# A change to a kernel

A Trainium2 kernel in raw Bass. Each change is traced through the code before it is run; then its result is given, and at the end why.

## The inputs

From the reference program:

~~~python
kernel_name = 'mk_vit_tower_d1_tok_img1024_r4_d50052'
~~~

The reference program's inputs, by name, type and shape:

~~~text
x: float32 [16, 256, 256, 1]
L0_tok_Wa: float32 [1024, 1]
L0_tok_ba: float32 [1]
L0_tok_Wd1: float32 [3072, 3]
L0_tok_bd1: float32 [3]
L0_tok_Wd2: float32 [12288, 3]
L0_tok_bd2: float32 [3]
L0_tok_Wd3: float32 [49152, 3]
L0_tok_bd3: float32 [3]
L0_attn_Wq: float32 [256, 256]
L0_attn_bq: float32 [256]
L0_attn_Wk: float32 [256, 256]
L0_attn_bk: float32 [256]
L0_attn_Wv: float32 [256, 256]
L0_attn_bv: float32 [256]
L0_ffn_w1: float32 [1024, 256]
L0_ffn_b1: float32 [1024]
L0_ffn_w2: float32 [256, 1024]
L0_ffn_b2: float32 [256]
~~~

## The kernel

This version passes the check below. Parts that the changes do not touch are left out, as marked.

~~~python
from contextlib import ExitStack
import numpy as np
import concourse.bass as bass
from concourse import mybir
ALU = mybir.AluOpType
ACT = mybir.ActivationFunctionType
AX_X = mybir.AxisListType.X
F32 = mybir.dt.float32
BF16 = mybir.dt.bfloat16
FP16 = mybir.dt.float16
FP8 = mybir.dt.float8e4
I32 = mybir.dt.int32
P = 128
IMAGES = 16
PAIRS = IMAGES // 2
TOK = 256
E = 256
HEADS = 16
HD = E // HEADS
W = 64
HID = 4 * E
EPS = 1e-5
BIG = 3.0e38
PARTS = ((0, 0), (0, 1), (0, 2), (1, 0), (1, 1), (2, 0))
KROWS = HD * len(PARTS)
VW = HD + 1
XC = 8 * 128
D1, D2, D3, DA = 0, 768, 960, 1008
OFF = dict(load_h=-6, ln1_stats=-4, ln1_rstd=-3, ln1_norm=-2, n1_hi=-2, n1_lo=-1, tr1=0, qt=1, q_rest=3, q_mid=4,
           q_low=5, put_q=6, kt=3, k_rest=5, k_mid=6, k_low=7, put_k=8, get0=8, get1=12, sa=12, v=12, v_again=13, max0=16, mt0=18,
           max1=20, mt1=22, load_res=22, sb=20, pv=21, ae0=25, ae1=29, res=30, ln2_stats=31, ln2_rstd=32, ln2_norm=33,
           n2_hi=34, n2_lo=35, tr2=36, up0=37, up1=38, up2=39, up3=40, down=42, out_add=45, store=46)
TOFF = dict(x_load=-28, wave_cols=-23, wave_rows=-22, wave_2=-21, wave_3=-20, dot0=-21, dot1=-21, dot2=-18, dots_2=-18,
            dots_3=-17, sums=-17, logits=-16, expo=-15, gates=-15, scale_deep=-14, scale_1=-13, merge_3=-13, merge_2=-12,
            merge_lo=-11, merge_hi=-10, merge_even=-9, merge_odd=-8, h_store=-7)
FIRST_SLOT = min(TOFF.values())
FIRST_ROUND, LAST_ROUND = 3, 6
LAST_SLOT = 8 * (IMAGES - 1) + max(OFF.values())
W_GROUPS = (dict(max=-7, scale=-6, split=-5, matrices=(0, 3)), dict(max=9, scale=10, split=11, matrices=(3, 4)))
ONES_ROW = 11
GENERAL = ((0, 0, "up3", 0), (0, 1, "tr1", 1), (1, 1, "qt", 0), (2, 0, "down", 1), (3, 0, "kt", 0), (4, 0, "tr2", 1),
           (4, 1, "v", 0), (5, 0, "up0", 1), (6, 0, "up1", 0), (7, 0, "up2", 1))
BANK = {name: bank for _, _, name, bank in GENERAL}
HI_LO = ((0, 0), (0, 1), (1, 0))
N_SCALE = 2.0 ** 11
W_TOP = 2.0 ** 14
W_LEAST = 2.0 ** -100
class Image:
    def __init__(self, r, c):
        self.r, self.c = r, c
        self.par = c % 2
        self.static = isinstance(r, int)
    def count(self, per, add=0):
        k = per * self.c + add
        return k if self.static else self.r * (2 * per) + k
    def half(self, per, add=0):
        k = per * (self.c // 2) + add
        return k if self.static else self.r * per + k
    def past(self, n):
        return not self.static or self.c >= n
    def back(self, n):
        return Image(self.r, self.c - n)
class Slot:
    def __init__(self, r, s):
        self.r, self.s = r, s
        self.static = isinstance(r, int)
    def image(self, off):
        c, rest = divmod(self.s - off, 8)
        if rest or (self.static and not 0 <= c < IMAGES):
            return None
        return Image(self.r, c)
    def stage(self, name):
        return self.image(OFF[name])
    def heads(self, name):
        for j in range(8):
            i = self.image(OFF[name] + j)
            if i is not None:
                yield i, j
    def pair(self, name):
        k, rest = divmod(self.s - TOFF[name], 16)
        if rest or (self.static and not 0 <= k < PAIRS):
            return None
        return Pair(self.r, k)
class Pair:
    def __init__(self, r, k):
        self.r, self.k = r, k
        self.static = isinstance(r, int)
    def count(self, per, add=0):
        k = per * self.k + add
        return k if self.static else self.r * per + k
    def index(self):
        return self.k if self.static else self.r + self.k
    def past(self, n):
        return not self.static or self.k >= n
def run_slots(engine, body):
    for s in range(FIRST_SLOT, 16 * FIRST_ROUND):
        body(Slot(0, s))
    with engine.Fori(FIRST_ROUND, LAST_ROUND) as r:
        for s in range(16):
            body(Slot(r, s))
    for s in range(16 * LAST_ROUND, LAST_SLOT + 1):
        body(Slot(0, s))
def build(nc, x, wqkv, w1, w2, wtok, small, rows, consts, out):
    h_dram = nc.dram_tensor("h_dram", [IMAGES, TOK, E], F32, kind="Internal").ap()
    qk_dram = nc.dram_tensor("qk_dram", [2, 2, 3, E, TOK], BF16, kind="Internal").ap()
    with ExitStack() as ctx:
        def sb(name, shape, dt=F32):
            return ctx.enter_context(nc.sbuf_tensor(name, shape, dt))
        def ps(name, shape):
            return ctx.enter_context(nc.psum_tensor(name, shape, F32))
        def sem(name):
            return ctx.enter_context(nc.semaphore(name))
        wqkv_sb = sb("wqkv_sb", [P, 3, 2, E])
        w1_sb = sb("w1_sb", [P, 2, HID])
        wqkv_16 = sb("wqkv_16", [P, 2, 3, 2, E], FP16)
        w1_16 = sb("w1_16", [P, 2, 2, HID], FP16)
        w_abs = sb("w_abs", [P, 2, 4])
        w_top = sb("w_top", [4, 4])
        w_diag = sb("w_diag", [4, 2, 4])
        w_scales = sb("w_scales", [P, 2, 4])
        ones4 = sb("ones4", [4, P])
        w_scale = w_scales[:].rearrange("p a m -> p (a m)")
        w2_raw = sb("w2_raw", [P, HID // P, E])
        w2_q = sb("w2_q", [P, HID // P, E], FP8)
        wtok_sb = sb("wtok_sb", [P, 3 * DA + 16])
        small_sb = sb("small_sb", [P, 16])
        rows_sb = sb("rows_sb", [P, 2 * E + 10])
        consts_sb = sb("consts_sb", [P, 2 * P + 20])
        b2_q = sb("b2_q", [P, E], FP16)
        ident_bf = sb("ident_bf", [P, P], BF16)
        ident_16 = sb("ident_16", [P, P], FP16)
        minus_half = sb("minus_half", [P, 2])
        n_scale = sb("n_scale", [P, 2])
        eps = sb("eps", [P, 2])
        ident = consts_sb[:, 0:P]
        same_image = consts_sb[:, P:2 * P]
        logit_scale = consts_sb[:, 2 * P:2 * P + 10]
# ... lines 138 to 140 left out
        bv, b2, logit_bias = rows_sb[:, 0:E], rows_sb[:, E:2 * E], rows_sb[:, 2 * E:2 * E + 10]
# ... lines 142 to 156 left out
        def bands(at, rows_):
            n = rows_ * 16 * rows_
            return [det[:, at + b * n:at + (b + 1) * n].rearrange("p (a b) -> p a b", a=rows_) for b in range(3)]
# ... lines 160 to 170 left out
        stack = [sb(f"stack_{t}", [KROWS + 1, 2, HEADS, TOK], BF16) for t in "qk"]
# ... lines 172 to 188 left out
        n2_16 = sb("n2_16", [P, 2, 2, E], FP16)
        n2t = sb("n2t", [P, 2, 2, TOK], FP16)
        hid_q = sb("hid_q", [P, HID // P, TOK], FP8)
        mlp_q = sb("mlp_q", [P, 2, E], FP16)
        final = sb("final", [P, 2, E])
        ps_a = ps("ps_a", [P, 2, 512])
        ps_b = ps("ps_b", [P, 2, 512])
        ps_o = ps("ps_o", [P, 2, 512])
        ps_g = ps("ps_g", [P, 2, 512])
        row_ps = [ps_o[:, g, 384:512].bitcast(BF16)[0:8, :] for g in range(2)]
        sums_ps = ps_g[:, BANK["up3"], 0:10]
        w_in = sem("w_in")
        tok_w_in = sem("tok_w_in")
        const_in = sem("const_in")
        x_in = sem("x_in")
        h_stored = sem("h_stored")
        h1_in = [sem(f"h1_in{k}") for k in range(2)]
        res_in = [sem(f"res_in{k}") for k in range(2)]
        qk_put = [sem(f"qk_put{k}") for k in range(2)]
        qk_got = [[sem(f"qk_got{g}{k}") for k in range(2)] for g in range(2)]
        row_in = [[sem(f"row_in{g}{k}") for k in range(2)] for g in range(2)]
        stored = sem("stored")
        S = {n: sem(n) for n in (
            "vals_set", "ones_set", "w_ready", "w_abs_in", "w_abs_done", "w_diag_in", "w_scale_done", "w_scale_in", "w_hi", "w_lo",
            "cols_split", "waved", "waved_deep", "dotted", "sums_done", "logits_in", "logits_ok", "expo_done", "scaled", "scaled_deep", "merged",
            "stats1", "rstd1_ready", "n1_ready", "tr1_done", "n1t_ready", "qt_done", "kt_done",
            "q_full", "k_full", "q_high", "k_high", "n1_hi", "n1_lo", "n2_hi", "n2_lo", "scale1", "scale2", "q_rest", "k_rest", "q_mid", "k_mid", "q_low", "k_low",
            "v_done", "vals_in", "vals_ready", "sa_done", "max_done", "neg_max_ready", "mt_done", "row_ready", "ghost_ready",
            "sb_done", "exp_done", "pv_done", "att_half", "h2_ready", "stats2_ready", "rstd2_ready", "n2_ready",
            "tr2_done", "n2t_ready", "up_done", "relu_done", "down_done", "mlp_ready", "final_ready", "pool_step", "eps1", "eps2")}
        emptied = {"tr1": ("n1t_ready", 1, 0), "qt": ("q_full", 1, 0), "kt": ("k_full", 1, 0), "v": ("vals_in", 1, 0),
                   "tr2": ("n2t_ready", 1, 0),
                   "up0": ("relu_done", 4, 0), "up1": ("relu_done", 4, 1), "up2": ("relu_done", 4, 2),
                   "up3": ("relu_done", 4, 3), "down": ("mlp_ready", 1, 0)}
        def wait_bank(pe, slot, stage):
            bank = BANK[stage]
            order = [(s, n) for s, _, n, b in GENERAL if b == bank]
            at = [n for _, n in order].index(stage)
            for back in range(1, 60):
                turn, k = divmod(at - back, len(order))
                s8, name = order[k]
                when = slot.s - slot.s % 8 + 8 * turn + s8
                if slot.static and not 0 <= (when - OFF[name]) // 8 < IMAGES:
                    continue
                sem_name, per, add = emptied[name]
                pe.wait_ge(S[sem_name], Slot(slot.r, when).stage(name).count(per, add + 1))
                return
        def wait_all(engine, *waits):
            ready = [(semaphore, value if isinstance(value, int) else engine.to_reg(value)) for semaphore, value in waits]
            for semaphore, value in ready:
                engine.wait_ge(semaphore, value)
        def wavelet(engine, TT, slot, mine):
            def split_rows(lo, hi, dets, apx):
                TT(apx, lo[:, 0::2, :], lo[:, 1::2, :], ALU.add)
                TT(dets[0], lo[:, 0::2, :], lo[:, 1::2, :], ALU.subtract)
                TT(dets[1], hi[:, 0::2, :], hi[:, 1::2, :], ALU.add)
                return TT(dets[2], hi[:, 0::2, :], hi[:, 1::2, :], ALU.subtract)
            def split_cols(src, lo, hi):
                TT(lo, src[:, :, 0::2], src[:, :, 1::2], ALU.add)
                return TT(hi, src[:, :, 0::2], src[:, :, 1::2], ALU.subtract)
            def merge_rows(a, b, dst):
                TT(dst[:, 0::2, :], a, b, ALU.add)
                TT(dst[:, 1::2, :], a, b, ALU.subtract)
            def merge_cols(lo, hi, dst, op, odd):
                TT(dst[:, :, odd::2], lo, hi, op)
# ... lines 254 to 295 left out
            if (p := slot.pair("merge_even")) is not None and mine(p):
                if p.past(1):
                    engine.wait_ge(h_stored, p.count(64))
                merge_cols(low[:], high[:], merged, ALU.add, 0)
            if (p := slot.pair("merge_odd")) is not None and mine(p):
                merge_cols(low[:], high[:], merged, ALU.subtract, 1)
                engine.drain().then_inc(S["merged"], 1)
        with nc.Block() as block:
            @block.sync
            def _(sp):
                def load_tokens(dst, image, semaphore):
                    src = h_dram[image.c if image.static else image.r * 2 + image.c]
                    sp.dma_start(dst, src.rearrange("(b p) e -> p b e", p=P)).then_inc(semaphore, 16)
                def weights():
                    sp.dma_start(wtok_sb[:], wtok).then_inc(tok_w_in, 16)
                    sp.dma_start(consts_sb[:], consts).then_inc(const_in, 16)
                    sp.dma_start(small_sb[:], small).then_inc(w_in, 16)
                    sp.dma_start(rows_sb[:], rows).then_inc(const_in, 16)
                    sp.dma_start(wqkv_sb[:], wqkv).then_inc(w_in, 16)
                    sp.dma_start(w1_sb[:], w1).then_inc(w_in, 16)
                    sp.dma_start(w2_raw[:], w2).then_inc(w_in, 16)
                def body(slot):
                    for g in range(2):
                        if (i := slot.stage(f"mt{g}")) is not None:
                            sp.wait_ge(S["row_ready"], i.count(2, g + 1))
                            sp.dma_start(stack[0][KROWS:KROWS + 1, i.par, 8 * g:8 * g + 8, :],
                                         neg_max_row[:, g, :]).then_inc(row_in[g][i.par], 16)
                    if (p := slot.pair("h_store")) is not None:
                        sp.wait_ge(S["merged"], p.count(1, 1))
                        for i in range(2):
                            for s in range(2):
                                rows_of = h_dram[p.index() * 2 + i, :, s * P:(s + 1) * P]
                                at = i * W + s * 32
                                sp.dma_start(rows_of.rearrange("(b j) c -> b j c", j=8),
                                             merged[at:at + 32, :, :]).then_inc(h_stored, 16)
                    if (i := slot.stage("load_h")) is not None:
                        wait_all(sp, (h_stored, i.half(64, 64)), *([(S["n1_ready"], i.count(1, -1))] if i.past(2) else []))
                        load_tokens(h1[:, i.par], i, h1_in[i.par])
                    for t, name, ready in ((0, "put_q", "q_low"), (1, "put_k", "k_low")):
                        if (i := slot.stage(name)) is not None:
                            wait_all(sp, (S[ready], i.count(1, 1)),
                                     *([(qk_got[g][i.par], i.half(96)) for g in range(2)] if i.past(2) else []))
                            sp.dma_start(qk_dram[i.par, t].rearrange("s (e p) t -> p s e t", p=P),
                                         parts[t][:]).then_inc(qk_put[i.par], 16)
                    for g in range(2):
                        if (i := slot.stage(f"get{g}")) is not None:
                            wait_all(sp, (qk_put[i.par], i.half(32, 32)),
                                     *([(S["sb_done"], i.count(HEADS, -2 * HEADS + 8 * (g + 1)))] if i.past(2) else []))
                            n = 0
                            for a in range(3):
                                many = len([q for q, _ in PARTS if q == a])
                                for t in range(2):
                                    src = qk_dram[i.par, t, :, g * P:(g + 1) * P, :].rearrange("s (d h) t -> s d (h t)", d=HD)
                                    src = src[a:a + 1].to_broadcast([many, HD, 8 * TOK]) if t == 0 else src[0:many]
                                    dst = stack[t][n * HD:(n + many) * HD, i.par, 8 * g:8 * g + 8, :]
                                    dst = dst.rearrange("p h t -> p (h t)")
                                    sp.dma_start(dst, src).then_inc(qk_got[g][i.par], 16)
                                n += many
                    if (i := slot.stage("load_res")) is not None:
                        if i.past(2):
                            sp.wait_ge(S["h2_ready"], i.count(1, -1))
                        load_tokens(res[:, i.par], i, res_in[i.par])
                    if (i := slot.stage("store")) is not None:
                        sp.wait_ge(S["final_ready"], i.count(1, 1))
                        dst = out[i.c if i.static else i.r * 2 + i.c]
                        sp.dma_start(dst, final[:]).then_inc(stored, 16)
                    if (p := slot.pair("x_load")) is not None:
                        if p.past(1):
                            sp.wait_ge(S["cols_split"], p.count(1))
                        sp.dma_start(xb[:], x[p.index()].rearrange("p (a b) -> p a b", a=8)).then_inc(x_in, 16)
                        if p.static and p.k == 0:
                            weights()
                run_slots(sp, body)
                sp.wait_ge(h_stored, 64 * PAIRS)
                for k in range(2):
                    sp.wait_ge(qk_put[k], 32 * PAIRS)
                sp.wait_ge(stored, 16 * IMAGES)
            @block.gpsimd
            def _(pool):
                nc.gpsimd.memset(minus_half[:], -0.5)
                nc.gpsimd.memset(eps[:], EPS)
                nc.gpsimd.memset(n_scale[:], N_SCALE)
                pool.drain()
                def inverse_std(mv, ve, rs, chain, chain2, i, done):
                    nc.gpsimd.tensor_tensor(ve[:], mv[:, :, 1], eps[:], ALU.add).then_inc(chain, 1)
                    pool.wait_ge(chain, i.count(1, 1))
                    nc.gpsimd.tensor_tensor(ve[:], ve[:], minus_half[:], ALU.pow).then_inc(chain2, 1)
                    pool.wait_ge(chain2, i.count(1, 1))
                    nc.gpsimd.tensor_tensor(rs[:], ve[:], n_scale[:], ALU.mult).then_inc(done, 1)
                def body(slot):
                    if (i := slot.stage("ln1_rstd")) is not None:
                        pool.wait_ge(S["stats1"], i.count(1, 1))
                        if i.past(1):
                            pool.wait_ge(S["n1_ready"], i.count(1))
                        inverse_std(mean_var, var_eps, rstd, S["eps1"], S["scale1"], i, S["rstd1_ready"])
                    if (i := slot.stage("ln2_rstd")) is not None:
                        pool.wait_ge(S["stats2_ready"], i.count(1, 1))
                        if i.past(1):
                            pool.wait_ge(S["n2_ready"], i.count(1))
                        inverse_std(mean_var2, var_eps2, rstd2, S["eps2"], S["scale2"], i, S["rstd2_ready"])
                    for t, name in enumerate("qk"):
                        if (i := slot.stage(f"{name}_low")) is not None:
                            pool.wait_ge(S[f"{name}_mid"], i.count(1, 1))
                            nc.gpsimd.tensor_tensor(parts[t][:, 2], rest[t][:], parts[t][:, 1],
                                                    ALU.subtract).then_inc(S[f"{name}_low"], 1)
                    for n, src, dst in ((1, n1, n1_16), (2, n2, n2_16)):
                        if (i := slot.stage(f"n{n}_lo")) is not None:
                            pool.wait_ge(S[f"n{n}_hi"], i.count(1, 1))
                            nc.gpsimd.tensor_tensor(dst[:, 1], src[:], dst[:, 0], ALU.subtract).then_inc(S[f"n{n}_lo"], 1)
                    if (i := slot.stage("res")) is not None:
                        pool.wait_ge(S["att_half"], i.count(2, 2))
                        pool.wait_ge(res_in[i.par], i.half(16, 16))
                        if i.past(2):
                            pool.wait_ge(S["final_ready"], i.count(1, -1))
                        nc.gpsimd.tensor_tensor(h2[:, i.par], att[:], res[:, i.par], ALU.add).then_inc(S["h2_ready"], 1)
                    if (i := slot.stage("out_add")) is not None:
                        pool.wait_ge(S["mlp_ready"], i.count(1, 1))
                        if i.past(1):
                            pool.wait_ge(stored, i.count(16))
                        nc.gpsimd.tensor_tensor(final[:], mlp_q[:], h2[:, i.par], ALU.add).then_inc(S["final_ready"], 1)
                    wavelet(pool, nc.gpsimd.tensor_tensor, slot, lambda p: not (p.static and p.k == 0))
                run_slots(pool, body)
            @block.scalar
            def _(act):
                def body(slot):
                    for n, group in enumerate(W_GROUPS):
                        if slot.static and slot.s == group["split"]:
                            act.wait_ge(S["w_scale_in"], n + 1)
                            for m in range(*group["matrices"]):
                                whole, split = (wqkv_sb[:, m], wqkv_16[:, 0, m]) if m < 3 else (w1_sb[:], w1_16[:, 0])
                                last = nc.scalar.activation(split, whole, ACT.Copy, scale=w_scale[:, m:m + 1])
                            last.then_inc(S["w_hi"], 1)
                    def wait_up():
                        for n in range(4):
                            if (i := slot.stage(f"up{n}")) is not None:
                                act.wait_ge(S["up_done"], i.count(4, n + 1))
                                if n == 0 and i.past(1):
                                    act.wait_ge(S["down_done"], i.count(1))
# ... lines 434 to 436 left out
                    def row_out(g):
                        if (i := slot.stage(f"mt{g}")) is not None:
                            act.wait_ge(S["mt_done"], i.count(2, g + 1))
                            if i.past(1):
                                act.wait_ge(row_in[g][1 - i.par], i.back(1).half(16, 16))
                            nc.scalar.activation(neg_max_row[:, g, :], row_ps[g], ACT.Copy).then_inc(S["row_ready"], 1)
# ... lines 443 to 457 left out
                    def exponential(k):
                        for i, j in slot.heads("sb"):
                            h = 2 * j + k
                            act.wait_ge(S["sb_done"], i.count(HEADS, h + 1))
                            if i.past(1) or h >= 4:
                                act.wait_ge(S["pv_done"], i.count(HEADS, h - 3))
                            nc.scalar.activation(probs[:, h % 4, :], ps_b[:, h % 2, 0:320], ACT.Exp).then_inc(S["exp_done"], 1)
                    exponential(0)
                    row_out(0)
# ... lines 467 to 506 left out
                        if (i := slot.stage(f"n{n}_hi")) is not None:
                            act.wait_ge(S[f"n{n}_ready"], i.count(1, 1))
                            if i.past(1):
                                act.wait_ge(S[f"tr{n}_done"], i.count(1))
                            nc.scalar.activation(dst[:, 0], src[:], ACT.Copy).then_inc(S[f"n{n}_hi"], 1)
                run_slots(act, body)
            @block.vector
            def _(dve):
                V = nc.vector
                def ones_row():
                    V.memset(stack[1][KROWS:KROWS + 1, :, :, :].bitcast(F32), float(np.array([0x3F803F80], np.uint32).view(np.float32)[0]))
                    dve.drain().then_inc(S["ones_set"], 1)
                def weights_max(n, m0, m1):
                    if n == 0:
                        dve.wait_ge(w_in, 64)
                        V.memset(w_abs[:], 0.0)
                        V.memset(ones4[:], 1.0)
                        V.tensor_copy(ident_bf[:], ident)
                        V.tensor_copy(ident_16[:], ident)
                        dve.drain()
                    flat = wqkv_sb[:].rearrange("p m k e -> p m (k e)") if n == 0 else w1_sb[:].rearrange("p k e -> p (k e)")
                    V.tensor_reduce(w_abs[:, 0, m0:m1], flat, AX_X, ALU.max)
                    V.tensor_reduce(w_abs[:, 1, m0:m1], flat, AX_X, ALU.min)
                    dve.drain()
                    V.tensor_scalar(w_abs[:, 1, m0:m1], w_abs[:, 1, m0:m1], -1.0, None, ALU.mult)
                    dve.drain()
                    V.tensor_tensor(w_abs[:, 0, m0:m1], w_abs[:, 0, m0:m1], w_abs[:, 1, m0:m1], ALU.max)
                    dve.drain().then_inc(S["w_abs_in"], 1)
                def weights_scale(n, m0, m1):
                    dve.wait_ge(S["w_abs_done"], n + 1)
                    V.tensor_reduce(w_top[:, 0:1], ps_b[0:4, 0, 0:P], AX_X, ALU.max)
                    dve.drain()
                    V.tensor_scalar(w_top[:, 1:2], w_top[:, 0:1], W_LEAST, None, ALU.max)
                    dve.drain()
                    V.tensor_scalar(w_top[:, 2:3].bitcast(I32), w_top[:, 1:2].bitcast(I32), 0x7F800000, None, ALU.bitwise_and)
                    dve.drain()
                    V.reciprocal(w_top[:, 3:4], w_top[:, 2:3])
                    dve.drain()
                    V.tensor_scalar(w_diag[:, 0], ident[0:4, 0:4], w_top[:, 3:4], W_TOP, ALU.mult, ALU.mult)
                    V.tensor_scalar(w_diag[:, 1], ident[0:4, 0:4], w_top[:, 2:3], 1.0 / (W_TOP * N_SCALE), ALU.mult, ALU.mult)
                    dve.drain().then_inc(S["w_diag_in"], 1)
                    dve.wait_ge(S["w_scale_done"], n + 1)
                    V.tensor_copy(w_scales[:, :, m0:m1], ps_b[:, 0, 0:8].rearrange("p (a m) -> p a m", a=2)[:, :, m0:m1])
                    dve.drain()
                    if n == 0:
                        V.tensor_scalar(w_scale[:, 4:5], w_scale[:, 4:5], float(HD) ** -0.5, None, ALU.mult)
                        V.tensor_scalar(bq, bq, float(HD) ** -0.5, None, ALU.mult)
                        dve.drain()
                    dve.drain().then_inc(S["w_scale_in"], 1)
                def weights_lo(n, m0, m1):
                    dve.wait_ge(S["w_hi"], n + 1)
                    for m in range(m0, m1):
                        whole, hi, lo = ((wqkv_sb[:, m], wqkv_16[:, 0, m], wqkv_16[:, 1, m]) if m < 3 else
                                         (w1_sb[:], w1_16[:, 0], w1_16[:, 1]))
                        V.scalar_tensor_tensor(out=lo, in0=whole, scalar=w_scale[:, m:m + 1], in1=hi,
                                               op0=ALU.mult, op1=ALU.subtract)
                    if n == 1:
                        V.tensor_copy(w2_q[:], w2_raw[:], saturate=False)
                        V.tensor_copy(b2_q[:], b2)
                    dve.drain().then_inc(S["w_ready"], 1)
                V.memset(ps_a[:], -BIG)
                V.memset(vals[:], 0.0)
                dve.drain()
                for c in (VW - 1, 2 * VW - 1):
                    V.memset(vals[:, :, :, c:c + 1], 1.0)
                V.memset(vals[0:W, :, :, 3 * VW - 1:3 * VW], 1.0)
                V.memset(vals[W:P, :, :, 4 * VW - 1:4 * VW], 1.0)
                dve.drain().then_inc(S["vals_set"], 1)
                def body(slot):
                    if slot.static:
                        for n, group in enumerate(W_GROUPS):
                            for when, step in (("max", weights_max), ("scale", weights_scale), ("split", weights_lo)):
                                if slot.s == group[when]:
                                    step(n, *group["matrices"])
                        if slot.s == ONES_ROW:
                            ones_row()
                    wavelet(dve, V.tensor_tensor, slot, lambda p: p.static and p.k == 0)
                    def maximum(k):
                        for i, j in slot.heads("sa"):
                            h = 2 * j + k
                            dve.wait_ge(S["sa_done"], i.count(HEADS, h + 1))
                            V.tensor_reduce(maxes[:, i.par, :, h], ps_a[:, h % 2, 0:384].rearrange("p (b k) -> p b k", b=2),
                                            AX_X, ALU.max).then_inc(S["max_done"], 1)
                    maximum(0)
                    if (i := slot.stage("ln1_stats")) is not None:
# ... lines 592 to 661 left out
                    for g in range(2):
                        if (i := slot.stage(f"max{g}")) is not None:
                            hs = slice(8 * g, 8 * g + 8)
                            dve.wait_ge(S["max_done"], i.count(HEADS, 8 * g + 8))
                            if g == 0 and i.past(2):
                                dve.wait_ge(S["mt_done"], i.count(2, -2))
# ... lines 668 to 671 left out
                            V.tensor_scalar(ghost_in[:, i.par, :, hs], neg_max[:, i.par, :, hs], 0.0, None,
                                            ALU.min).then_inc(S["neg_max_ready"], 1)
                    for g in range(2):
                        if (i := slot.stage(f"ae{g}")) is not None:
                            dve.wait_ge(S["pv_done"], i.count(HEADS, 8 * g + 8))
                            dve.wait_ge(S["ghost_ready"], i.count(1, 1))
                            if g == 0 and i.past(1):
# ... lines 679 to 718 left out
                    if (i := slot.stage("v")) is not None:
                        dve.wait_ge(S["v_done"], i.count(1, 1))
                        if i.past(2):
                            dve.wait_ge(S["pv_done"], i.count(HEADS, -HEADS))
                        for b in range(2):
                            last = V.scalar_tensor_tensor(
# ... lines 725 to 728 left out
                    if (p := slot.pair("sums")) is not None:
                        dve.wait_ge(S["sums_done"], p.count(1, 1))
                        if p.static and p.k == 0:
                            dve.wait_ge(const_in, 32)
                        V.tensor_tensor(logit[:], sums_ps, logit_scale, ALU.mult).then_inc(S["logits_in"], 1)
                run_slots(dve, body)
            @block.tensor
            def _(pe):
                mm = nc.tensor.matmul
                def general(stage):
                    return ps_g[:, BANK[stage], :]
                def transposes(src, dst):
                    dst = dst.bitcast(FP16).rearrange("p (s e b t) -> p s e b t", s=2, e=2, b=2)
                    for part in range(2):
                        for e in range(2):
                            for b in range(2):
                                last = nc.tensor.transpose(dst[:, part, e, b, :], src[:, part, b, e * P:(e + 1) * P], ident_16[:])
                    return last
                def product(dst, weights, tokens):
                    for n, (a, b) in enumerate(HI_LO):
                        for k in range(2):
                            last = mm(dst, weights(a, k), tokens(b, k), start=(n + k == 0), stop=(n == len(HI_LO) - 1 and k == 1))
                    return last
                def scores_by_query(i, h):
                    q, k, dst = stack[0][0:KROWS, i.par, h, :], stack[1][0:KROWS, i.par, h, :], ps_a[:, h % 2, :]
                    mm(dst[:, 0:128], q[:, 0:128], k[:, 0:128], start=True, stop=True)
                    mm(dst[W:P, 128:192], q[:, 64:128], k[:, 128:192], start=True, stop=True)
                    mm(dst[:, 192:320], q[:, 128:256], k[:, 128:256], start=True, stop=True)
                    mm(dst[W:P, 320:384], q[:, 192:256], k[:, 64:128], start=True, stop=True).then_inc(S["sa_done"], 1)
                def scores_by_key(i, h):
                    q, k, dst = stack[0][:, i.par, h, :], stack[1][:, i.par, h, :], ps_b[:, h % 2, :]
                    mm(dst[:, 0:128], k[:, 0:128], q[:, 0:128], start=True, stop=True)
                    mm(dst[:, 128:256], k[:, 128:256], q[:, 128:256], start=True, stop=True)
                    mm(dst[0:W, 256:320], k[:, 128:192], q[:, 64:128], start=True, stop=True)
                    mm(dst[W:P, 256:320], k[:, 64:128], q[:, 192:256], start=True, stop=True).then_inc(S["sb_done"], 1)
                def attend(i, h):
                    pr, v = probs[:, h % 4, :], vals[:, i.par, h, :]
                    dst = ps_o[:, h // 8, (h % 8) * 2 * VW:(h % 8 + 1) * 2 * VW]
                    mm(dst[:, 0:VW], pr[:, 0:128], v[:, 0:VW], start=(h % 8 == 0), stop=False, skip_group_check=True)
                    mm(dst[:, VW:2 * VW], pr[:, 128:256], v[:, VW:2 * VW], start=False, stop=False, skip_group_check=True)
                    mm(dst[W:P, :], pr[:, 256:320], v[:, 2 * VW:4 * VW], start=False, stop=True,
                       skip_group_check=True).then_inc(S["pv_done"], 1)
                def body(slot):
                    for n, group in enumerate(W_GROUPS):
                        if slot.static and slot.s == group["max"]:
                            pe.wait_ge(S["w_abs_in"], n + 1)
                            nc.tensor.transpose(ps_b[0:4, 0, 0:P], w_abs[:, 0], ident).then_inc(S["w_abs_done"], 1)
                        if slot.static and slot.s == group["scale"]:
                            pe.wait_ge(S["w_diag_in"], n + 1)
                            mm(ps_b[:, 0, 0:8], ones4[:], w_diag[:].rearrange("q a m -> q (a m)"),
                               start=True, stop=True).then_inc(S["w_scale_done"], 1)
                    def heads(j8):
                        for i, j in slot.heads("sb"):
                            h = 2 * j + j8
                            if h % 8 == 0:
                                pe.wait_ge(row_in[h // 8][i.par], i.half(16, 16))
                            if i.past(1) or h >= 2:
                                pe.wait_ge(S["exp_done"], i.count(HEADS, h - 1))
                            if not i.past(2) and h == 0:
                                pe.wait_ge(S["ones_set"], 1)
                            scores_by_key(i, h)
                        for i, j in slot.heads("sa"):
                            h = 2 * j + j8
                            if h % 8 == 0:
                                pe.wait_ge(qk_got[h // 8][i.par], i.half(96, 96))
                            if i.past(1) or h >= 2:
                                pe.wait_ge(S["max_done"], i.count(HEADS, h - 1))
                            else:
                                pe.wait_ge(S["vals_set"], 1)
                            scores_by_query(i, h)
                        for i, j in slot.heads("pv"):
                            h = 2 * j + j8
                            if h == 0:
                                pe.wait_ge(S["vals_ready"], i.count(1, 1))
                            if h % 8 == 0:
                                pe.wait_ge(S["row_ready"], i.count(2, h // 8 + 1))
                            pe.wait_ge(S["exp_done"], i.count(HEADS, h + 1))
                            attend(i, h)
                    def wait_down():
                        if (i := slot.stage("down")) is not None:
                            pe.wait_ge(S["relu_done"], i.count(4, 4))
                            wait_bank(pe, slot, "down")
# ... lines 811 to 826 left out
                    for n, (place, name) in enumerate(stages):
# ... lines 828 to 833 left out
                        if name == "tr1":
                            pe.wait_ge(S["n1_lo"], i.count(1, 1))
                            wait_bank(pe, slot, name)
                            if not i.past(1):
                                pe.wait_ge(S["w_ready"], 1)
                            transposes(n1_16, g).then_inc(S["tr1_done"], 1)
                        elif name in ("qt", "kt"):
# ... lines 841 to 843 left out
                            for e in range(2):
                                dst = g[:, e * TOK:(e + 1) * TOK]
                                if t == 0:
                                    def tokens(part, k):
                                        return n1t[:, i.par, part, k, 0:TOK]
                                else:
                                    dst = dst.rearrange("p (b t) -> p b t", b=2)
                                    def tokens(part, k):
                                        return n1t[:, i.par, part, k, :].rearrange("p (a t) -> p a t", a=2)[:, :, 0:P]
                                last = product(dst, lambda part, k: wqkv_16[:, part, t, k, e * P:(e + 1) * P], tokens)
                            last.then_inc(S[f"{name}_done"], 1)
                        elif name == "v":
                            wait_bank(pe, slot, name)
                            for b, at in ((0, 0), (1, 3 * W)):
                                last = product(g[:, b * E:(b + 1) * E], lambda part, k: n1t[:, i.par, part, k, at:at + P],
                                               lambda part, k: wqkv_16[:, part, 2, k, :])
                            last.then_inc(S["v_done"], 1)
                        elif name == "tr2":
                            pe.wait_ge(S["n2_lo"], i.count(1, 1))
                            if not i.past(1):
                                pe.wait_ge(S["w_ready"], 2)
                            wait_bank(pe, slot, name)
                            transposes(n2_16, g).then_inc(S["tr2_done"], 1)
                        elif name in ("up0", "up1", "up2", "up3"):
                            n = int(name[2])
                            pe.wait_ge(S["n2t_ready"], i.count(1, 1))
                            wait_bank(pe, slot, name)
                            for f in (2 * n, 2 * n + 1):
                                last = product(g[:, (f % 2) * TOK:(f % 2 + 1) * TOK],
                                               lambda part, k: w1_16[:, part, k, f * P:(f + 1) * P],
                                               lambda part, k: n2t[:, part, k, :])
                            last.then_inc(S["up_done"], 1)
                        else:
                            for b in range(2):
                                for f in range(HID // P):
                                    last = mm(g[:, b * E:(b + 1) * E], hid_q[:, f, b * P:(b + 1) * P], w2_q[:, f, :],
                                              start=(f == 0), stop=(f == HID // P - 1))
                            last.then_inc(S["down_done"], 1)
                    if len(stages) == 1 and stages[0][0] == 0:
                        heads(1)
                    if (p := slot.pair("sums")) is not None:
# ... lines 885 to 887 left out
                        wait_bank(pe, Slot(slot.r, slot.s + 1), "up3")
                        mm(sums_ps, same_image, dots[:], start=True, stop=True).then_inc(S["sums_done"], 1)
                run_slots(pe, body)
def kernel(x, L0_tok_Wa, L0_tok_ba, L0_tok_Wd1, L0_tok_bd1, L0_tok_Wd2, L0_tok_bd2, L0_tok_Wd3, L0_tok_bd3,
# ... lines 892 to 896 left out
    def a(v):
        return np.asarray(v)
    strips = np.concatenate([np.arange(0, 16), np.arange(24, 32), np.arange(16, 24)])
    pixels = a(x).reshape(PAIRS, 2, 32, 8, 2, P)[:, :, strips].transpose(0, 1, 4, 2, 3, 5).reshape(PAIRS, P, XC)
    def band_weights(wd, rows_):
        w = a(wd).reshape(3, 32, rows_, 2, 16 * rows_, 3)[:, strips].transpose(5, 3, 1, 0, 2, 4)
        return w.reshape(3, 64, 3 * 16 * rows_ * rows_)
# ... lines 904 to 906 left out
    wtok = np.concatenate([bands, wa], axis=1)
    wtok = np.concatenate([wtok, wtok], axis=0)
    def k_major(w):
        return a(w).T.reshape(-1, P, w.shape[0]).transpose(1, 0, 2)
    def by_partition(v):
        return a(v).reshape(-1, P).T
    def on_all(v):
        return np.broadcast_to(a(v)[None], (P, v.shape[0]))
    def feature_major(w):
        return a(w).reshape(2, 8, HD, -1).transpose(0, 2, 1, 3).reshape(a(w).shape)
    wqkv = np.stack([k_major(feature_major(L0_attn_Wq)), k_major(feature_major(L0_attn_Wk)), k_major(L0_attn_Wv)], axis=1)
    ghosts = np.zeros((P, 2), np.float32)
    ghosts[0:W, 0] = np.arange(W)
    ghosts[0:W, 1] = W - 1 - np.arange(W)
    floor = np.where(ghosts > 0, 0.0, -BIG).astype(np.float32)
    small = np.concatenate([by_partition(feature_major(L0_attn_bq)), by_partition(feature_major(L0_attn_bk)), by_partition(L0_ffn_b1), ghosts, floor], axis=1)
    rows = np.concatenate([on_all(v) for v in (L0_attn_bv, L0_ffn_b2, L0_tok_bd3, L0_tok_bd2, L0_tok_bd1, L0_tok_ba)], axis=1)
    level = np.array([1, 1, 1, 2, 2, 2, 3, 3, 3, 3], np.float32)
    image_of = np.arange(P) // 64
    consts = np.concatenate([np.eye(P, dtype=np.float32), (image_of[:, None] == image_of[None]).astype(np.float32),
                             np.broadcast_to(0.5 ** level, (P, 10)).astype(np.float32),
                             np.broadcast_to(0.25 ** level, (P, 10)).astype(np.float32)], axis=1)
    host = dict(x=pixels, wqkv=wqkv, w1=k_major(L0_ffn_w1), w2=k_major(L0_ffn_w2), wtok=wtok, small=small, rows=rows,
                consts=consts)
    host = {k: np.ascontiguousarray(v) for k, v in host.items()}
    nc = bacc.Bacc("TRN2", target_bir_lowering=False, num_devices=1)
    aps = {k: nc.dram_tensor(k, v.shape, mybir.dt.from_np(v.dtype), kind="ExternalInput").ap() for k, v in host.items()}
    out = nc.dram_tensor("out", [IMAGES, P, 2, E], F32, kind="ExternalOutput").ap()
    build(nc, out=out, **aps)
    got = run_bass_kernel_spmd(nc, [host], core_ids=[0]).results[0]["out"]
    c0c1, c3, c2 = got[:, :, 0], got[:, 0:W, 1], got[:, W:P, 1]
    return np.concatenate([c0c1, c2, c3], axis=1)
~~~

## The check

Each version is built for the chip and then run in the instruction-level simulator with its race detector on. The run must end, and the outputs must be finite and agree with the reference within bounds. A version can fail by a data race, a semaphore race, a deadlock, NaN or inf, wrong values, a read of memory that it has not written, or a refusal by the build. The simulator fills memory that was never written with NaN and refuses most reads of bytes that still belong to an earlier tile.

## Change 1, to the kernel above

~~~diff
--- before.py
+++ after.py
@@ -1,5 +1,4 @@
 from contextlib import ExitStack
-import numpy as np
 import concourse.bass as bass
 from concourse import mybir
 ALU = mybir.AluOpType
@@ -36,8 +35,8 @@
 FIRST_SLOT = min(TOFF.values())
 FIRST_ROUND, LAST_ROUND = 3, 6
 LAST_SLOT = 8 * (IMAGES - 1) + max(OFF.values())
-W_GROUPS = (dict(max=-7, scale=-6, split=-5, matrices=(0, 3)), dict(max=9, scale=10, split=11, matrices=(3, 4)))
-ONES_ROW = 11
+W_GROUPS = (dict(max=-7, sum=-7, scale=-6, split=-5, matrices=(0, 3)), dict(max=21, sum=22, scale=22, split=23, matrices=(3, 4)))
+W2_SLOT = 24
 GENERAL = ((0, 0, "up3", 0), (0, 1, "tr1", 1), (1, 1, "qt", 0), (2, 0, "down", 1), (3, 0, "kt", 0), (4, 0, "tr2", 1),
            (4, 1, "v", 0), (5, 0, "up0", 1), (6, 0, "up1", 0), (7, 0, "up2", 1))
 BANK = {name: bank for _, _, name, bank in GENERAL}
@@ -100,7 +99,7 @@
             body(Slot(r, s))
     for s in range(16 * LAST_ROUND, LAST_SLOT + 1):
         body(Slot(0, s))
-def build(nc, x, wqkv, w1, w2, wtok, small, rows, consts, out):
+def build(nc, x, wqkv, w1, w2, wtok, small, rows, consts, bf16_ones, out):
     h_dram = nc.dram_tensor("h_dram", [IMAGES, TOK, E], F32, kind="Internal").ap()
     qk_dram = nc.dram_tensor("qk_dram", [2, 2, 3, E, TOK], BF16, kind="Internal").ap()
     with ExitStack() as ctx:
@@ -114,11 +113,10 @@
         w1_sb = sb("w1_sb", [P, 2, HID])
         wqkv_16 = sb("wqkv_16", [P, 2, 3, 2, E], FP16)
         w1_16 = sb("w1_16", [P, 2, 2, HID], FP16)
-        w_abs = sb("w_abs", [P, 2, 4])
-        w_top = sb("w_top", [4, 4])
-        w_diag = sb("w_diag", [4, 2, 4])
+        w_abs = sb("w_abs", [P, 4])
+        w_sum = sb("w_sum", [P, 4])
         w_scales = sb("w_scales", [P, 2, 4])
-        ones4 = sb("ones4", [4, P])
+        ones = sb("ones", [P, P])
         w_scale = w_scales[:].rearrange("p a m -> p (a m)")
         w2_raw = sb("w2_raw", [P, HID // P, E])
         w2_q = sb("w2_q", [P, HID // P, E], FP8)
@@ -196,6 +194,7 @@
         ps_o = ps("ps_o", [P, 2, 512])
         ps_g = ps("ps_g", [P, 2, 512])
         row_ps = [ps_o[:, g, 384:512].bitcast(BF16)[0:8, :] for g in range(2)]
+        w_sum_ps = ps_g[:, BANK["up1"], 0:4]
         sums_ps = ps_g[:, BANK["up3"], 0:10]
         w_in = sem("w_in")
         tok_w_in = sem("tok_w_in")
@@ -209,7 +208,7 @@
         row_in = [[sem(f"row_in{g}{k}") for k in range(2)] for g in range(2)]
         stored = sem("stored")
         S = {n: sem(n) for n in (
-            "vals_set", "ones_set", "w_ready", "w_abs_in", "w_abs_done", "w_diag_in", "w_scale_done", "w_scale_in", "w_hi", "w_lo",
+            "vals_set", "w_ready", "w_abs_in", "w_sum_done", "w_scale_in", "w_hi", "w_lo",
             "cols_split", "waved", "waved_deep", "dotted", "sums_done", "logits_in", "logits_ok", "expo_done", "scaled", "scaled_deep", "merged",
             "stats1", "rstd1_ready", "n1_ready", "tr1_done", "n1t_ready", "qt_done", "kt_done",
             "q_full", "k_full", "q_high", "k_high", "n1_hi", "n1_lo", "n2_hi", "n2_lo", "scale1", "scale2", "q_rest", "k_rest", "q_mid", "k_mid", "q_low", "k_low",
@@ -312,6 +311,9 @@
                     sp.dma_start(small_sb[:], small).then_inc(w_in, 16)
                     sp.dma_start(rows_sb[:], rows).then_inc(const_in, 16)
                     sp.dma_start(wqkv_sb[:], wqkv).then_inc(w_in, 16)
+                    for k in range(2):
+                        sp.dma_start(stack[1][KROWS:KROWS + 1, k].rearrange("p h t -> p (h t)").bitcast(F32),
+                                     bf16_ones[k:k + 1, :]).then_inc(w_in, 16)
                     sp.dma_start(w1_sb[:], w1).then_inc(w_in, 16)
                     sp.dma_start(w2_raw[:], w2).then_inc(w_in, 16)
                 def body(slot):
@@ -513,45 +515,31 @@
             @block.vector
             def _(dve):
                 V = nc.vector
-                def ones_row():
-                    V.memset(stack[1][KROWS:KROWS + 1, :, :, :].bitcast(F32), float(np.array([0x3F803F80], np.uint32).view(np.float32)[0]))
-                    dve.drain().then_inc(S["ones_set"], 1)
                 def weights_max(n, m0, m1):
                     if n == 0:
-                        dve.wait_ge(w_in, 64)
+                        dve.wait_ge(w_in, 96)
                         V.memset(w_abs[:], 0.0)
-                        V.memset(ones4[:], 1.0)
+                        V.memset(ones[:], 1.0)
                         V.tensor_copy(ident_bf[:], ident)
                         V.tensor_copy(ident_16[:], ident)
                         dve.drain()
                     flat = wqkv_sb[:].rearrange("p m k e -> p m (k e)") if n == 0 else w1_sb[:].rearrange("p k e -> p (k e)")
-                    V.tensor_reduce(w_abs[:, 0, m0:m1], flat, AX_X, ALU.max)
-                    V.tensor_reduce(w_abs[:, 1, m0:m1], flat, AX_X, ALU.min)
-                    dve.drain()
-                    V.tensor_scalar(w_abs[:, 1, m0:m1], w_abs[:, 1, m0:m1], -1.0, None, ALU.mult)
-                    dve.drain()
-                    V.tensor_tensor(w_abs[:, 0, m0:m1], w_abs[:, 0, m0:m1], w_abs[:, 1, m0:m1], ALU.max)
+                    V.tensor_reduce(w_abs[:, m0:m1], flat, AX_X, ALU.max, apply_absolute_value=True)
                     dve.drain().then_inc(S["w_abs_in"], 1)
                 def weights_scale(n, m0, m1):
-                    dve.wait_ge(S["w_abs_done"], n + 1)
-                    V.tensor_reduce(w_top[:, 0:1], ps_b[0:4, 0, 0:P], AX_X, ALU.max)
+                    dve.wait_ge(S["w_sum_done"], n + 1)
+                    V.tensor_scalar(w_sum[:, m0:m1], w_sum_ps[:, m0:m1], W_LEAST, None, ALU.max)
                     dve.drain()
-                    V.tensor_scalar(w_top[:, 1:2], w_top[:, 0:1], W_LEAST, None, ALU.max)
+                    V.tensor_scalar(w_sum[:, m0:m1].bitcast(I32), w_sum[:, m0:m1].bitcast(I32), 0x7F800000, None,
+                                    ALU.bitwise_and)
                     dve.drain()
-                    V.tensor_scalar(w_top[:, 2:3].bitcast(I32), w_top[:, 1:2].bitcast(I32), 0x7F800000, None, ALU.bitwise_and)
+                    V.reciprocal(w_scales[:, 0, m0:m1], w_sum[:, m0:m1])
+                    V.tensor_scalar(w_scales[:, 1, m0:m1], w_sum[:, m0:m1], 1.0 / (W_TOP * N_SCALE), None, ALU.mult)
                     dve.drain()
-                    V.reciprocal(w_top[:, 3:4], w_top[:, 2:3])
-                    dve.drain()
-                    V.tensor_scalar(w_diag[:, 0], ident[0:4, 0:4], w_top[:, 3:4], W_TOP, ALU.mult, ALU.mult)
-                    V.tensor_scalar(w_diag[:, 1], ident[0:4, 0:4], w_top[:, 2:3], 1.0 / (W_TOP * N_SCALE), ALU.mult, ALU.mult)
-                    dve.drain().then_inc(S["w_diag_in"], 1)
-                    dve.wait_ge(S["w_scale_done"], n + 1)
-                    V.tensor_copy(w_scales[:, :, m0:m1], ps_b[:, 0, 0:8].rearrange("p (a m) -> p a m", a=2)[:, :, m0:m1])
-                    dve.drain()
+                    V.tensor_scalar(w_scales[:, 0, m0:m1], w_scales[:, 0, m0:m1], W_TOP, None, ALU.mult)
                     if n == 0:
                         V.tensor_scalar(w_scale[:, 4:5], w_scale[:, 4:5], float(HD) ** -0.5, None, ALU.mult)
                         V.tensor_scalar(bq, bq, float(HD) ** -0.5, None, ALU.mult)
-                        dve.drain()
                     dve.drain().then_inc(S["w_scale_in"], 1)
                 def weights_lo(n, m0, m1):
                     dve.wait_ge(S["w_hi"], n + 1)
@@ -560,9 +548,10 @@
                                          (w1_sb[:], w1_16[:, 0], w1_16[:, 1]))
                         V.scalar_tensor_tensor(out=lo, in0=whole, scalar=w_scale[:, m:m + 1], in1=hi,
                                                op0=ALU.mult, op1=ALU.subtract)
-                    if n == 1:
-                        V.tensor_copy(w2_q[:], w2_raw[:], saturate=False)
-                        V.tensor_copy(b2_q[:], b2)
+                    dve.drain().then_inc(S["w_ready"], 1)
+                def second_weights():
+                    V.tensor_copy(w2_q[:], w2_raw[:], saturate=False)
+                    V.tensor_copy(b2_q[:], b2)
                     dve.drain().then_inc(S["w_ready"], 1)
                 V.memset(ps_a[:], -BIG)
                 V.memset(vals[:], 0.0)
@@ -578,8 +567,8 @@
                             for when, step in (("max", weights_max), ("scale", weights_scale), ("split", weights_lo)):
                                 if slot.s == group[when]:
                                     step(n, *group["matrices"])
-                        if slot.s == ONES_ROW:
-                            ones_row()
+                        if slot.s == W2_SLOT:
+                            second_weights()
                     wavelet(dve, V.tensor_tensor, slot, lambda p: p.static and p.k == 0)
                     def maximum(k):
                         for i, j in slot.heads("sa"):
@@ -770,13 +759,13 @@
                        skip_group_check=True).then_inc(S["pv_done"], 1)
                 def body(slot):
                     for n, group in enumerate(W_GROUPS):
-                        if slot.static and slot.s == group["max"]:
+                        if slot.static and slot.s == group["sum"]:
                             pe.wait_ge(S["w_abs_in"], n + 1)
-                            nc.tensor.transpose(ps_b[0:4, 0, 0:P], w_abs[:, 0], ident).then_inc(S["w_abs_done"], 1)
-                        if slot.static and slot.s == group["scale"]:
-                            pe.wait_ge(S["w_diag_in"], n + 1)
-                            mm(ps_b[:, 0, 0:8], ones4[:], w_diag[:].rearrange("q a m -> q (a m)"),
-                               start=True, stop=True).then_inc(S["w_scale_done"], 1)
+                            if n == 1:
+                                wait_bank(pe, slot, "up1")
+                            mm(w_sum_ps, ones[:], w_abs[:], start=True, stop=True).then_inc(S["w_sum_done"], 1)
+                        if slot.static and slot.s == group["split"] + 1:
+                            pe.wait_ge(S["w_scale_in"], n + 1)
                     def heads(j8):
                         for i, j in slot.heads("sb"):
                             h = 2 * j + j8
@@ -785,7 +774,7 @@
                             if i.past(1) or h >= 2:
                                 pe.wait_ge(S["exp_done"], i.count(HEADS, h - 1))
                             if not i.past(2) and h == 0:
-                                pe.wait_ge(S["ones_set"], 1)
+                                pe.wait_ge(w_in, 96)
                             scores_by_key(i, h)
                         for i, j in slot.heads("sa"):
                             h = 2 * j + j8
@@ -861,7 +850,7 @@
                         elif name == "tr2":
                             pe.wait_ge(S["n2_lo"], i.count(1, 1))
                             if not i.past(1):
-                                pe.wait_ge(S["w_ready"], 2)
+                                pe.wait_ge(S["w_ready"], 3)
                             wait_bank(pe, slot, name)
                             transposes(n2_16, g).then_inc(S["tr2_done"], 1)
                         elif name in ("up0", "up1", "up2", "up3"):
@@ -926,8 +915,9 @@
     consts = np.concatenate([np.eye(P, dtype=np.float32), (image_of[:, None] == image_of[None]).astype(np.float32),
                              np.broadcast_to(0.5 ** level, (P, 10)).astype(np.float32),
                              np.broadcast_to(0.25 ** level, (P, 10)).astype(np.float32)], axis=1)
+    bf16_ones = np.full((2, HEADS * TOK // 2), 0x3F803F80, np.uint32).view(np.float32)
     host = dict(x=pixels, wqkv=wqkv, w1=k_major(L0_ffn_w1), w2=k_major(L0_ffn_w2), wtok=wtok, small=small, rows=rows,
-                consts=consts)
+                consts=consts, bf16_ones=bf16_ones)
     host = {k: np.ascontiguousarray(v) for k, v in host.items()}
     nc = bacc.Bacc("TRN2", target_bir_lowering=False, num_devices=1)
     aps = {k: nc.dram_tensor(k, v.shape, mybir.dt.from_np(v.dtype), kind="ExternalInput").ap() for k, v in host.items()}
~~~

### Trace

1. The diff, hunk by hunk.
- Imports: `import numpy as np` at module level is removed.
- Constants: `W_GROUPS` gains `sum`; group 1 moves from slots 9/10/11 to 21/22/23. `ONES_ROW` goes and `W2_SLOT = 24` comes.
- `build` takes `bf16_ones`. `w_abs` becomes [P,4]; `w_top` and `w_diag` go; `w_sum` [P,4] comes; `ones4` becomes `ones` [P,P].
- PSUM: `w_sum_ps = ps_g[:, BANK["up1"], 0:4]`.
- Semaphores: `ones_set`, `w_abs_done`, `w_diag_in` and `w_scale_done` go; `w_sum_done` comes.
- SP: two DMAs of ones into row KROWS of `stack[1]`, each adding 16 to `w_in`.
- DVE: absolute-value reduce, new scale chain, `second_weights` split off.
- PE: one matmul at `sum`, one wait at `split`+1, `w_in` 96 for the ones row, `w_ready` 3 for tr2.
- Host: the `bf16_ones` array.

2. Is `np` still defined where it is used? The removed `ones_row` used it inside `build`, and no other printed line of `build` does. `kernel` uses `np.asarray`, `np.full` and `np.concatenate`. It also uses `bacc` and `run_bass_kernel_spmd`, which the module head never imported in the passing version. Those names must come from elsewhere, and lines 892 to 896 of `kernel` are left out. A local numpy import probably stands with them. This stays a small open risk.

3. `w_in` counts. The DMAs on it are small, wqkv, ones k=0, ones k=1, w1 and w2: 6 × 16 = 96. DVE waits `w_in, 96` and PE waits `w_in, 96`. Both are the full total, so no partial mix of DMA completions can satisfy them. The Trainium skill, "DMA: Bandwidth & Descriptors", warns about two DMAs in flight sharing one semaphore; that warning concerns thresholds below the sum. Printed ACT reads of `wqkv_sb` and `w1_sb` wait for `w_scale_in`, which DVE raises only after its own wait. Any `w_in` wait in a left-out line cannot be judged.

4. The ones row. KROWS = 16·6 = 96. `stack[1][96:97, k]` is [1,16,256] BF16, flattened to 4096 elements, or 2048 as F32. The source row `bf16_ones[k:k+1, :]` is HEADS·TOK/2 = 2048 F32. Shapes and dtypes match, so no cast is asked of an SP DMA. Every element holds 0x3F803F80, two bf16 ones. Other writers of `stack[1]` are the get DMAs, on rows 0 to 95 (n·HD up to 96), which is disjoint. The -max row goes to `stack[0]`. The first readers are `scores_by_key` for images 0 and 1 at h=0, under `not i.past(2)`, now behind `w_in` 96. Later images follow in PE order. Both parities are written before either is read.

5. Group 0 on the banks. BANK["up1"] is 0, the same bank as `sums_ps`. Before slot -7, bank 0 holds the sums of pair 0 from slot -17, which DVE reads in the same slot. Can the new matmul at -7 meet that read? PE waits `w_abs_in` ≥ 1, raised by a DVE drain in slot -7, which follows the read. It is ordered. DVE then reads `w_sum_ps` in slot -6. The next PE writer of bank 0 is sums of pair 1, at 16-17 = -1. Its `wait_bank(..., "up3")` at slot 0 finds no earlier image and waits on nothing. The added `pe.wait_ge(S["w_scale_in"], 1)` at slot -4 covers it, since DVE raises that after the PSUM read and several drains.

6. Group 1. At slot 22 PE calls `wait_bank(pe, slot, "up1")`. The bank 0 order is up3(0), qt(1), kt(3), v(4), up1(6). back=1 gives v with when = 16+4 = 20, image (20-12)/8 = 1, which is valid. The wait is `vals_in` ≥ 2. PE issued that v in slot 20, DVE's stage v is also slot 20, and kt was emptied before v was written. So bank 0 is free and no accumulation group is open there when `start=True` clears its bits.
Next writers of bank 0: up1 of image 0 is slot 38, up3 is slot 40, sums fall at 15 and 31, and qt of image 3 is slot 25. PE waits `w_scale_in` ≥ 2 at the top of slot 24, so qt comes after DVE's read of slot 22. No bank conflict appears.

7. Is there a cycle through slots 21 to 24? DVE slot 21 raises `w_abs_in` to 2 without waiting on PE. DVE slot 22 waits `w_sum_done` ≥ 2, which needs PE to have finished slot 21. PE in slot 21 runs: sb of image 0, h=2,3, needing `exp_done` ≥ 1 and 2 (ACT slot 20); sa of image 1, h=2,3, needing `max_done` ≥ 17 and 18 (DVE slot 20); pv of image 0, h=0,1, needing `exp_done` 1 and 2, `row_ready` 1 (mt0, slot 18) and `vals_ready` from around slot 13. None needs DVE slot 22. At the top of slot 22 PE needs `vals_in` ≥ 2, from DVE slot 20. DVE slot 23 waits `w_hi` ≥ 2, from the top of ACT slot 23, whose `w_scale_in` ≥ 2 is met in DVE slot 22. The printed ACT work of slot 22 looks only to the same or earlier slots. The chain moves forward. For group 0 in slots -7 to -4 no attention stage is alive.

8. Operands. The matmul has `ones` [128,128] F32 stationary and `w_abs` [128,4] moving, with output [128,4] within one bank. `w_abs` is zeroed first, so column 3 is 0 in group 0 and no NaN enters. `ones` is memset and drained before `w_abs_in`. `w_abs[:, 3:4]` is rewritten in slot 21, after DVE has passed `w_sum_done` ≥ 1, hence after PE's read. DVE reads one PSUM input as F32, which is legal. The name `apply_absolute_value` appears only here, and the Trainium skill does not say whether the builder takes it; it is a plausible reduce option.

9. Values. The old scale came from the top absolute value; the new one comes from the sum of 128 per-partition maxima, so sum ≥ max. The mask 0x7F800000 leaves a power of two p ≤ sum < 2p. Scaled weights stay under 2^14·2 = 2^15, below the fp16 limit. If the sum is 128 times the max, the largest scaled weight is about 2^7. Its hi part has steps of 2^-3, and lo keeps residuals to about 2^-15, so hi plus lo still carries over 20 bits. Smaller weights bottom out at the fp16 step of 2^-24, about 2^-31 of the top.
Column layout: `w_scales[:,0]` = 2^14/p, `w_scales[:,1]` = p/(W_TOP·N_SCALE), as before. The reciprocal and its W_TOP multiply are separated by a drain. `w_scale[:, 4:5]` is a=1, m=0, written before that drain, then multiplied by HD^-0.5, and is disjoint from the row-0 write. The final drain raises `w_scale_in`. Group 1 touches columns 3 and 7 only, apart from columns 4 to 6 that running stages may read.

10. Later weights. `w_ready` reaches 1 at slot -5, 2 at 23 and 3 at 24, all by DVE drains. tr1 of image 0 needs 1. tr2 at slot 36 needs 3, so `w1_16`, `w2_q` and `b2_q` exist before up0 (37) and down (42). Removed waits on `w_abs_done`, `w_diag_in` and `w_scale_done` go with their increments. `ps_b` loses its early users and needs nothing in place. SBUF use shrinks: `ones` costs the same 512 bytes per partition as `ones4`.

11. Weighing. No ordering or value fault was found. The riskiest new access is the matmul into `ps_g` bank 0 at slot 22; `wait_bank(pe, slot, "up1")` before it and `pe.wait_ge(S["w_scale_in"], n + 1)` at slot 24 after it close it. What remains is the numpy name, the reduce keyword and unseen `w_in` waits. The forecast is a pass.

Verdict before the run: it passes the check (chance of passing: 86 in 100).

### Result

The version passed the check.

## Why change 1 passed

A near version failed with a data race:

~~~text
PsumBankConflict: PSUM bank conflict (core 0): PE WRITE(ps_b) and the earlier Activation READ(ps_b) both use PSUM bank 2, partitions 0-31, and nothing orders them: the earlier instruction is Activation instruction #41 and engine PE is only synchronized with Activation instructions through #39.
Prior Instruction I-1358 : ACT Activation wait:S[sb_done]>=1 out=[dt.float32@probs_set:[[1280, 128], [1, 320]]] in=[dt.float32@ps_b_set:[[1024, 128], [1, 320]], 0, 1, 0] func=ActivationFunctionType.Exp  update:S[exp_done]++1
[cut]
~~~

From that version to this one:

~~~diff
--- before.py
+++ after.py
@@ -36,5 +36,5 @@
 FIRST_ROUND, LAST_ROUND = 3, 6
 LAST_SLOT = 8 * (IMAGES - 1) + max(OFF.values())
-W_GROUPS = (dict(max=-7, scale=-6, split=-5, matrices=(0, 3)), dict(max=21, scale=22, split=23, matrices=(3, 4)))
+W_GROUPS = (dict(max=-7, sum=-7, scale=-6, split=-5, matrices=(0, 3)), dict(max=21, sum=22, scale=22, split=23, matrices=(3, 4)))
 W2_SLOT = 24
 GENERAL = ((0, 0, "up3", 0), (0, 1, "tr1", 1), (1, 1, "qt", 0), (2, 0, "down", 1), (3, 0, "kt", 0), (4, 0, "tr2", 1),
@@ -195,4 +195,5 @@
         ps_g = ps("ps_g", [P, 2, 512])
         row_ps = [ps_o[:, g, 384:512].bitcast(BF16)[0:8, :] for g in range(2)]
+        w_sum_ps = ps_g[:, BANK["up1"], 0:4]
         sums_ps = ps_g[:, BANK["up3"], 0:10]
         w_in = sem("w_in")
@@ -528,5 +529,5 @@
                 def weights_scale(n, m0, m1):
                     dve.wait_ge(S["w_sum_done"], n + 1)
-                    V.tensor_scalar(w_sum[:, m0:m1], ps_b[:, 0, m0:m1], W_LEAST, None, ALU.max)
+                    V.tensor_scalar(w_sum[:, m0:m1], w_sum_ps[:, m0:m1], W_LEAST, None, ALU.max)
                     dve.drain()
                     V.tensor_scalar(w_sum[:, m0:m1].bitcast(I32), w_sum[:, m0:m1].bitcast(I32), 0x7F800000, None,
@@ -759,7 +760,11 @@
                 def body(slot):
                     for n, group in enumerate(W_GROUPS):
-                        if slot.static and slot.s == group["max"]:
+                        if slot.static and slot.s == group["sum"]:
                             pe.wait_ge(S["w_abs_in"], n + 1)
-                            mm(ps_b[:, 0, 0:4], ones[:], w_abs[:], start=True, stop=True).then_inc(S["w_sum_done"], 1)
+                            if n == 1:
+                                wait_bank(pe, slot, "up1")
+                            mm(w_sum_ps, ones[:], w_abs[:], start=True, stop=True).then_inc(S["w_sum_done"], 1)
+                        if slot.static and slot.s == group["split"] + 1:
+                            pe.wait_ge(S["w_scale_in"], n + 1)
                     def heads(j8):
                         for i, j in slot.heads("sb"):
~~~

The easiest place to break is group 1's matmul, which now runs while attention is already in flight.

In the near version it wrote `ps_b[:, 0, 0:4]` at `group["max"]`, slot 21, at the top of PE's body. Image 0's first `scores_by_key` ran in slot 20, and ACT reads that bank in `exponential`. PE's first wait for that read is `exp_done` ≥ 1, in `heads` at h=2 of slot 21, after the matmul. `w_abs_in` comes from DVE, which had waited for nothing at or after that read, so it does not order PE behind it. The message shows this pair: a PE write against the `Exp` that waits `sb_done` ≥ 1, on PSUM bank 2.

This version writes `w_sum_ps` in `ps_g` bank 0 at slot 22. `wait_bank(pe, slot, "up1")` resolves to v of image 1 (slot 20) and waits `vals_in` ≥ 2, so the last user has been emptied. DVE reads the sum in slot 22. `pe.wait_ge(S["w_scale_in"], n + 1)` at slot 24 holds PE before qt of image 3 writes bank 0 in slot 25. That qt's own `wait_bank` would ask only for `vals_in` again.

The deciding rule is that two engines on one bank and quadrant must be ordered. The message and the Trainium skill's PSUM page both state it.

On a chip. No chip run of this version is shown, and a pass in the simulator leaves that open.

The trace in hindsight. The forecast was right. Step 6 decided it: slot 22, v of image 1 at slot 20, `vals_in` ≥ 2, and the `w_scale_in` wait at slot 24 before qt at 25 all recount correctly. Step 5 does the same for group 0, with sums at -17 and -1 and the wait at -4. The pass settles the open doubts of steps 2 and 8 (the numpy name and `apply_absolute_value`) and, for the simulator, unseen `w_in` waits. Steps 2 and 3 touched left-out lines and said so; step 8 called the keyword plausible, which was a guess.

To carry over. When one-off setup work moves later into a pipelined schedule and borrows a PSUM bank, find the bank's last reader before it and next writer after it at the new slot, and check for a wait on each side placed before the access, not later in the same slot.
